# A change to a kernel

A Trainium2 kernel in raw Bass. Each change is traced through the code before it is run; then its result is given, and at the end why.

## The inputs

The reference program's inputs, by name, type and shape:

~~~text
x: float32 [1250, 128]
src: int32 [20000]
dst: int32 [20000]
edge_attr_50: float32 [20000, 50]
edge_weight: float32 [20000]
L0_gnn_f_w0: float32 [50, 128]
L0_gnn_f_b0: float32 [128]
L0_gnn_f_w1: float32 [128, 128]
L0_gnn_f_b1: float32 [128]
L0_gnn_f_w2: float32 [128, 128]
L0_gnn_f_b2: float32 [128]
L0_gnn_f_w3: float32 [128, 128]
L0_gnn_f_b3: float32 [128]
L0_gnn_lin1_w: float32 [128, 128]
L0_gnn_lin2_w: float32 [128, 128]
L0_gnn_lin2_b: float32 [128]
L0_gnn_lin_w: float32 [128, 128]
L0_gnn_lin_b: float32 [128]
~~~

## The kernel

This version passes the check below. Parts that the changes do not touch are left out, as marked.

~~~python
from contextlib import ExitStack
import concourse.bass as bass
from concourse import mybir
NODES, EDGES, FEAT, EDGE_FEAT = 1250, 20000, 128, 50
CUTOFF = 10.0
PI = 3.141592653589793
LN_EPS = 1e-5
TILE = 125
TILES = EDGES // TILE
TILES_PER_GROUP = 4
GROUP = TILE * TILES_PER_GROUP
GROUPS = EDGES // GROUP
PAIRS = GROUPS // 2
PAIR_TILES = 2 * TILES_PER_GROUP
ROWS = 128
NODE_CHUNKS = -(-NODES // ROWS)
NODES_PAD = NODE_CHUNKS * ROWS
FULL_CHUNKS = NODES // ROWS
REST = NODES - FULL_CHUNKS * ROWS
WINDOW = 64
MAX_PASSES = -(-NODES // WINDOW)
LAST_WINDOW = 2 * WINDOW
AGG_COLS = NODES + LAST_WINDOW
ODD_BASE = 64
RAW_GROUPS = 2
LN_STEPS = 8
GATHER_SLOTS = 8
TURN_PAIRS = 4
TURNS = PAIRS // TURN_PAIRS
LAST_TURN = TURNS - 1
LOAD_TURNS = PAIRS // 2
PICK_TILE = TILES_PER_GROUP - 1
FIRST_PICK = 3
PICKS = PAIRS - 1 - FIRST_PICK
def gathers_of(g):
    return TILES_PER_GROUP - (g % 2 and FIRST_PICK <= g // 2 < PAIRS - 1)
def uses_through(k):
    return k // TURN_PAIRS + (k % TURN_PAIRS > 0)
def gnn_layer(nc, lin1_xT, x_nodes, srcT, edge_tables, picked_src, dst_groups, edge_attrT, w_mlp, w_node, biases, row_b3, out):
    fp32 = mybir.dt.float32
    int32 = mybir.dt.int32
    bf16 = mybir.dt.bfloat16
    fp16 = mybir.dt.float16
    ALU = mybir.AluOpType
    ACT = mybir.ActivationFunctionType
    AX_X = mybir.AxisListType.X
    GELU = ACT.Gelu_apprx_tanh
    with ExitStack() as ctx:
        def sb(name, shape, dt=fp32):
            return ctx.enter_context(nc.sbuf_tensor(name, shape, dt))
        def sem(name):
            return ctx.enter_context(nc.semaphore(name))
        lin1_xT_sb = sb("lin1_xT_sb", [FEAT, FEAT + NODES_PAD])
        w_mlp_sb = sb("w_mlp_sb", [FEAT, 4, FEAT])
        w_node_sb = sb("w_node_sb", [FEAT, 2, FEAT])
        biases_sb = sb("biases_sb", [FEAT, 5])
        row_b3_sb = sb("row_b3_sb", [TILE, FEAT])
        xT_biased = sb("xT_biased", [FEAT, NODES_PAD])
        x_redo = sb("x_redo", [FEAT, LAST_WINDOW])
        xf_sb = sb("xf_sb", [ROWS, NODE_CHUNKS, FEAT])
        xf_dram = nc.dram_tensor("xf_dram", [NODES, FEAT], fp32, kind="Internal").ap()
# ... lines 62 to 74 left out
        lo_hi = sb("lo_hi", [GROUPS, 2])
        ident = sb("ident", [ROWS, ROWS])
        ones = sb("ones", [GROUPS, ROWS])
        diag = sb("diag", [GROUPS, 2, GROUPS])
        iota_i = sb("iota_i", [ROWS, MAX_PASSES * WINDOW], int32)
        iota_f = sb("iota_f", [ROWS, MAX_PASSES * WINDOW])
        lo_row = sb("lo_row", [1, GROUPS])
        last_lo = sb("last_lo", [ROWS, 1])
# ... lines 83 to 104 left out
        messages = sb("messages", [TILE, 4, TILES_PER_GROUP, FEAT])
        hit = sb("hit", [TILE, PAIR_TILES, WINDOW])
        onehot = sb("onehot", [TILE, 2, PAIR_TILES, WINDOW])
        hit_last = sb("hit_last", [TILE, PAIR_TILES, LAST_WINDOW])
        onehot_last = sb("onehot_last", [TILE, PAIR_TILES, LAST_WINDOW])
        aggT = sb("aggT", [FEAT, AGG_COLS])
        picked_i = sb("picked_i", [1, PICKS * TILE], int32)
# ... lines 112 to 117 left out
        nodeT = sb("nodeT", [FEAT, NODES_PAD])
        redoT = sb("redoT", [FEAT, LAST_WINDOW])
        stats = sb("stats", [ROWS, NODE_CHUNKS + 1, 6])
        mean_var = sb("mean_var", [ROWS, NODE_CHUNKS + 1, 2])
# ... lines 122 to 125 left out
        normed = sb("normed", [ROWS, NODE_CHUNKS, FEAT])
        normed_redo = sb("normed_redo", [LAST_WINDOW, FEAT])
        def bank(name):
            return ctx.enter_context(nc.psum_tensor(name, [128, 512], fp32))
# ... lines 130 to 139 left out
        out_bank = (ps23[1], ps_pick, ps1[0][:, 2 * FEAT:4 * FEAT])
        redo_bank = ps1[1][:, 0:LAST_WINDOW]
        out_redo = ps23[0][0:LAST_WINDOW, 0:FEAT]
        columns_bank = ps_agg[0:TILE, LAST_WINDOW:LAST_WINDOW + WINDOW]
        cut_from = LAST_WINDOW + WINDOW
        cut_bank = ps_agg[0:TILE, cut_from:cut_from + TILES]
        last_columns = ps_agg[0:TILE, cut_from + TILES:cut_from + TILES + LAST_WINDOW]
        def out_rows_of(c):
            k = c // 4
            return out_bank[k][:, (c - 4 * k) * FEAT:(c - 4 * k + 1) * FEAT]
# ... lines 150 to 197 left out
        last_base_ready = sem("last_base_ready")
        hit_done = sem("hit_done")
        message_done = sem("message_done")
        group_begun = sem("group_begun")
        scatter_done = sem("scatter_done")
# ... lines 203 to 214 left out
        node_gelu_done = sem("node_gelu_done")
        node3_done = sem("node3_done")
        ln_step = sem("ln_step")
        var_done = sem("var_done")
# ... lines 219 to 227 left out
        def _(sp):
            def load_edges(pair, slot):
                for b in range(2):
                    sp.dma_start(edge_in[b * ODD_BASE:b * ODD_BASE + EDGE_FEAT, slot, :],
                                 edge_attrT[bass.ds(pair, 1), b, :, :].rearrange("o f e -> (o f) e"))\
                        .then_inc(edge_loaded[slot], 16)
            sp.dma_start(src_idx[:, :], srcT).then_inc(src_loaded, 16)
            sp.dma_start(lin1_xT_sb[:, 0:x_split], lin1_xT[:, 0:x_split]).then_inc(x_first_loaded, 16)
            sp.dma_start(lin1_xT_sb[:, x_split:FEAT + NODES], lin1_xT[:, x_split:FEAT + NODES])\
                .then_inc(x_second_loaded, 16)
            sp.dma_start(tables[:, :, :], edge_tables).then_inc(tables_loaded, 16)
            load_edges(0, 0)
            load_edges(1, 1)
            xf_rows = xf_dram[0:FULL_CHUNKS * ROWS, :].rearrange("(c p) f -> p c f", p=ROWS)
            for k, (c0, c1) in enumerate(chunk_cuts):
                sp.wait_ge(xf_copied, k + 1)
                full = min(c1, FULL_CHUNKS)
                sp.dma_start(xf_rows[:, c0:full, :], xf_sb[:, c0:full, :]).then_inc(xf_stored, 16)
            sp.dma_start(xf_dram[FULL_CHUNKS * ROWS:NODES, :], xf_sb[0:REST, FULL_CHUNKS, :]).then_inc(xf_stored, 16)
            sp.wait_ge(passes_ready, 1)
            passes = sp.value_load(passes_i[0:1, 0:1], min_val=1, max_val=MAX_PASSES)
            sp.wait_ge(last_base_ready, 1)
            out_rows = out[0:FULL_CHUNKS * ROWS, :].rearrange("(c p) f -> p c f", p=ROWS)
            with sp.Fori(0, passes) as r:
                redo_row = sp.value_load(redo_col[0:1, bass.ds(r, 1)], min_val=0, max_val=NODES - LAST_WINDOW)
                with sp.Fori(0, LOAD_TURNS) as j:
                    next_even = sp.snap((j * 2 + 2) % PAIRS)
                    next_odd = sp.snap((j * 2 + 3) % PAIRS)
                    sp.wait_ge(l1_done, r * GROUPS + j * 4 + 2)
                    load_edges(next_even, 0)
                    sp.wait_ge(l1_done, r * GROUPS + j * 4 + 4)
                    load_edges(next_odd, 1)
                for k, (c0, c1) in enumerate(pieces):
                    sp.wait_ge(normed_done[k], r + 1)
                    full = min(c1, FULL_CHUNKS)
                    sp.dma_start(out_rows[:, c0:full, :], normed[:, c0:full, :]).then_inc(out_stored, 16)
                sp.dma_start(out[FULL_CHUNKS * ROWS:NODES, :], normed[0:REST, FULL_CHUNKS, :]).then_inc(out_stored, 16)
                sp.wait_ge(redo_normed, r + 1)
                sp.wait_ge(out_stored, r * 80 + 64)
                sp.sem_inc(pass_closed, 1)
                sp.dma_start(out[bass.ds(redo_row, LAST_WINDOW), :], normed_redo[:, :]).then_inc(out_stored, 16)
            for q in range(2):
                sp.wait_ge(edge_loaded[q], passes * (32 * LOAD_TURNS) + 32)
                sp.sem_inc(loads_drained, 1)
            sp.wait_ge(out_stored, passes * 80)
            sp.sem_inc(loads_drained, 1)
        @block.gpsimd
        def _(pool):
            nc.gpsimd.iota(iota_i[:, :], pattern=[[1, MAX_PASSES * WINDOW]], base=0, channel_multiplier=0)\
                .then_inc(consts_ready, 1)
            nc.gpsimd.memset(ones[:, :], 1.0).then_inc(consts_ready, 1)
            nc.gpsimd.memset(ident[:, :], 0.0).then_inc(consts_ready, 1)
            nc.gpsimd.iota(node_ids_i[:, :], pattern=[[ROWS, NODE_CHUNKS]], base=0, channel_multiplier=1)\
                .then_inc(consts_ready, 1)
            pool.wait_ge(consts_ready, 4)
            nc.gpsimd.affine_select(out=ident[:, :], in_=ident[:, :], compare_op=ALU.not_equal, fill=1.0,
                                    base=0, pattern=[[-1, ROWS]], channel_multiplier=1).then_inc(consts_ready, 1)
            pool.wait_ge(src_loaded, 16)
            for g in range(RAW_GROUPS):
                for t in range(TILES_PER_GROUP):
                    tile = g * TILES_PER_GROUP + t
                    nc.gpsimd.indirect_dma_start(
                        out=raw_x[:, g, t, :], out_offset=None, in_=x_nodes[:, :],
                        in_offset=bass.IndirectOffsetOnAxis(ap=src_idx[:, tile:tile + 1], axis=0),
                    ).then_inc(raw_landed[g], 16)
            pool.wait_ge(passes_ready, 1)
            passes = pool.value_load(passes_i[0:1, 0:1], min_val=1, max_val=MAX_PASSES)
            pool.wait_ge(xf_stored, 64)
            with pool.Fori(0, passes) as r:
                for g in range(RAW_GROUPS, GROUPS):
                    b = g % GATHER_SLOTS
                    ahead = g - (GATHER_SLOTS - 1) - (GATHER_SLOTS if g // 2 == TURN_PAIRS else 0)
                    pool.wait_ge(message_done, r * GROUPS + (message_credit + ahead))
                    pool.sem_inc(group_begun, 1)
                    for t in range(gathers_of(g)):
                        tile = g * TILES_PER_GROUP + t
                        nc.gpsimd.indirect_dma_start(
                            out=gathered[0:TILE, b, t, :], out_offset=None, in_=xf_dram[:, :],
                            in_offset=bass.IndirectOffsetOnAxis(ap=src_idx[0:TILE, tile:tile + 1], axis=0),
                        ).then_inc(gather_landed[b] if g < GROUPS - 1 else last_landed[t], 16)
        @block.scalar
        def _(act):
# ... lines 310 to 315 left out
            nc.scalar.activation(cosine[:, :], clamped[:, :], ACT.Sin, bias=half_pi[:, 0:1],
                                 scale=-PI / CUTOFF).then_inc(cosine_ready, 1)
            for k, (c0, c1) in enumerate(chunk_cuts):
                act.wait_ge(xf_product, k + 1)
                nc.scalar.activation(xf_sb[:, c0:c1, :], xf_bank[k][:, 0:(c1 - c0) * FEAT]
                                     .rearrange("p (c f) -> p c f", f=FEAT), ACT.Copy).then_inc(xf_copied, 1)
            nc.scalar.activation(act_scratch[:, 0:1], half_pi[:, 0:1], GELU)
            act.dma_start(w_node_sb[:, :, :], w_node).then_inc(late_loaded, 16)
            def gelu(out_ap, in_ap, layer, done):
                if layer is None:
                    nc.scalar.activation(out_ap, in_ap, GELU).then_inc(done, 1)
                else:
                    nc.scalar.activation(out_ap, in_ap, GELU, bias=biases_sb[:, layer:layer + 1]).then_inc(done, 1)
            act.wait_ge(w_loaded, 48)
            def gelu1(before, p, b):
                act.wait_ge(l1_done, before * (2 * TURN_PAIRS) + (2 * p + b + 1))
                gelu(h1[:, b, :], ps1[b][:, 0:GROUP], 0, act1_done)
            def gelu2(before, p, b):
                act.wait_ge(l2_done, before * (2 * TURN_PAIRS) + (2 * p + b + 1))
                gelu(h2[:, b, :], ps23[b][:, 0:GROUP], 1, act2_done)
            def gelu3(before, p, b):
                act.wait_ge(l3_done, before * (2 * TURN_PAIRS) + (2 * p + b + 1))
                gelu(h3[:, b, :], ps23[b][:, 0:GROUP], 2, act3_done)
            def gelu4(before, p, b):
                act.wait_ge(bias4_done, before * (2 * TURN_PAIRS) + (2 * p + b + bias4_credit + 1))
                slot = (2 * p + b) % 4
                gelu(h4[:, slot, :, :], pre4[:, slot, :, :], None, act4_done)
            def copy_raw(r, g):
                act.wait_ge(raw_turned, r * RAW_GROUPS + g + 1)
                nc.scalar.activation(raw_xT[:, g, :], ps_raw[g][:, :], ACT.Copy).then_inc(raw_copied, 1)
# ... lines 346 to 350 left out
            with act.Fori(0, passes) as r:
# ... lines 352 to 358 left out
                def pair(before, p):
                    gelu4(before, p - 1, 0)
                    gelu2(before, p, 0)
                    gelu2(before, p, 1)
                    gelu4(before, p - 1, 1)
                    gelu1(before, p + 1, 0)
                    gelu1(before, p + 1, 1)
                    if p == 1:
                        copy_raw(r, 0)
                        copy_raw(r, 1)
                    elif p == 3:
                        nc.scalar.activation(xT_biased[:, :], xT_sb, ACT.Identity, bias=biases_sb[:, 4:5])\
                            .then_inc(x_biased, 1)
                        act.wait_ge(last_base_ready, 1)
                        redo = act.value_load(redo_col[0:1, bass.ds(r, 1)], min_val=0, max_val=NODES - LAST_WINDOW)
                        nc.scalar.activation(x_redo[:, :], lin1_xT_sb[:, bass.ds(redo + FEAT, LAST_WINDOW)], ACT.Identity,
                                             bias=biases_sb[:, 4:5]).then_inc(x_biased, 1)
                    gelu3(before, p, 0)
                    gelu3(before, p, 1)
                for p in range(1, 2 * TURN_PAIRS):
                    pair(first, p)
                with act.Fori(1, LAST_TURN) as j:
                    for p in (4, 5, 6, 7):
                        pair(r * TURNS + j, p)
                last = r * TURNS + LAST_TURN
                gelu4(last, 3, 0)
                gelu4(last, 3, 1)
                def node_gelu(k):
                    n0, n1 = pieces[k][0] * ROWS, pieces[k][1] * ROWS
                    act.wait_ge(node2_done, r * 4 + (k + 1))
                    gelu(nodeT[:, n0:n1], node_bank[k][:, 0:n1 - n0], 3, node_gelu_done)
                def root(k, c0, c1):
                    act.wait_ge(var_done, r * 4 + (k + 1))
                    nc.scalar.activation(std[:, c0:c1].rearrange("p (c o) -> p c o", o=1), mean_var[:, c0:c1, 1:2],
                                         ACT.Sqrt, bias=eps[:, 0:1]).then_inc(std_done, 1)
                node_gelu(0)
# ... lines 395 to 405 left out
                act.wait_ge(node2_done, r * 4 + 4)
                gelu(redoT[:, :], redo_bank, 3, node_gelu_done)
                nc.scalar.activation(act_scratch[:, 1:2], half_pi[:, 0:1], ACT.Sqrt)
                root(3, NODE_CHUNKS, NODE_CHUNKS + 1)
                act.sem_inc(pass_closed, 1)
        @block.tensor
        def _(pe):
            pe.wait_ge(pad_zeroed, 1)
            for k, (c0, c1) in enumerate(chunk_cuts):
                if k == 0:
                    pe.wait_ge(x_first_loaded, 16)
                if k == 1:
                    pe.wait_ge(x_second_loaded, 16)
                for c in range(c0, c1):
                    last = nc.tensor.matmul(xf_bank[k][:, (c - c0) * FEAT:(c - c0 + 1) * FEAT],
                                            xT_sb[:, c * ROWS:(c + 1) * ROWS], lin1_sb, start=True, stop=True)
                last.then_inc(xf_product, 1)
            pe.wait_ge(consts_ready, 5)
            pe.wait_ge(diag_ready, 2)
            nc.tensor.matmul(ps_agg[:, 0:2 * GROUPS], ones[0:GROUPS, :],
                             diag[:, :, :].rearrange("p a g -> p (a g)"), start=True, stop=True).then_inc(rows_ready, 1)
            pe.wait_ge(w_loaded, 48)
            def layer1(loads, slot):
                pe.wait_ge(edge_loaded[slot], loads)
                for b in range(2):
                    rows = slice(b * ODD_BASE, b * ODD_BASE + EDGE_FEAT)
                    nc.tensor.matmul(ps1[b][:, 0:GROUP], w0[b], edge_in[rows, slot, :],
                                     start=True, stop=True).then_inc(l1_done, 1)
            layer1(32, 0)
            pe.wait_ge(passes_ready, 1)
            passes = pe.value_load(passes_i[0:1, 0:1], min_val=1, max_val=MAX_PASSES)
            with pe.Fori(0, passes) as r:
                def layer2(before, p, b):
                    pe.wait_ge(act1_done, before * (2 * TURN_PAIRS) + (2 * p + b + 1))
                    nc.tensor.matmul(ps23[b][:, 0:GROUP], w_mlp_sb[:, 1, :], h1[:, b, :],
                                     start=True, stop=True).then_inc(l2_done, 1)
                def layer3(before, p, b):
                    pe.wait_ge(act2_done, before * (2 * TURN_PAIRS) + (2 * p + b + 1))
                    nc.tensor.matmul(ps23[b][:, 0:GROUP], w_mlp_sb[:, 2, :], h2[:, b, :],
                                     start=True, stop=True).then_inc(l3_done, 1)
                def layer4(before, p, b):
                    g = before * (2 * TURN_PAIRS) + (2 * p + b)
                    pe.wait_ge(act3_done, g + 1)
                    pe.wait_ge(bias4_done, g + (bias4_credit - 1))
                    for t in range(TILES_PER_GROUP):
                        last = nc.tensor.matmul(ps4[b][0:TILE, t * FEAT:(t + 1) * FEAT],
                                                h3[:, b, t * TILE:(t + 1) * TILE], w_mlp_sb[:, 3, :],
                                                start=True, stop=True)
                    last.then_inc(l4_done, 1)
                def next_layer1(before, p):
                    layer1(before * (16 * TURN_PAIRS) + 32 * ((p + 1) // 2 + 1), (p + 1) % 2)
                def scatter_last(t):
                    b, tile = t // TILES_PER_GROUP, t % TILES_PER_GROUP
                    if t == 0:
                        pe.wait_ge(message_done, r * GROUPS + (GROUPS - 1 + message_credit))
                    elif b == 1 and tile < TILES_PER_GROUP - 1:
                        pe.wait_ge(last_message, r * (TILES_PER_GROUP - 1) + tile + 1)
                    elif b == 1:
                        pe.wait_ge(message_done, r * GROUPS + (GROUPS + message_credit))
                    ins = nc.tensor.matmul(ps_agg[:, 0:LAST_WINDOW], messages[:, 2 + b, tile, :], onehot_last[:, t, :],
                                           start=(t == 0), stop=(t == PAIR_TILES - 1))
                    if t == PAIR_TILES - 1:
                        ins.then_inc(scatter_done, 2)
                def scatter(before, p, b):
                    g, slot = before * (2 * TURN_PAIRS) + (2 * p + b), (2 * p + b) % 4
                    pe.wait_ge(message_done, g + (message_credit + 1))
                    pe.wait_ge(agg_added, before * (2 * TURN_PAIRS) + (2 * p + agg_credit))
                    for t in range(TILES_PER_GROUP):
                        last = nc.tensor.matmul(ps_agg[:, b * WINDOW:(b + 1) * WINDOW], messages[:, slot, t, :],
                                                onehot[:, p % 2, b * TILES_PER_GROUP + t, :],
                                                start=(t == 0), stop=(t == TILES_PER_GROUP - 1))
                    last.then_inc(scatter_done, 1)
                def turn_raw(g):
                    pe.wait_ge(raw_landed[g], 16 * TILES_PER_GROUP)
                    pe.wait_ge(agg_added, r * GROUPS + agg_credit)
                    pe.wait_ge(message_done, r * GROUPS + message_credit)
                    for t in range(TILES_PER_GROUP):
                        last = nc.tensor.matmul(ps_raw[g][:, t * ROWS:(t + 1) * ROWS], raw_x[:, g, t, :], ident[:, :],
                                                start=True, stop=True)
                    last.then_inc(raw_turned, 1)
                def lin1_raw(g):
                    pe.wait_ge(raw_copied, r * RAW_GROUPS + g + 1)
                    for t in range(TILES_PER_GROUP):
                        last = nc.tensor.matmul(ps_raw[g][:, t * FEAT:(t + 1) * FEAT],
                                                raw_xT[:, g, t * ROWS:(t + 1) * ROWS], lin1_sb, start=True, stop=True)
                    last.then_inc(raw_product, 1)
                def spread_pick_row(before, turn, p):
                    pe.wait_ge(picked_cast, r + 1)
                    pe.wait_ge(message_done, before * (2 * TURN_PAIRS) + (2 * p + message_credit))
                    nc.tensor.matmul(ps_pick[:, 3 * FEAT:3 * FEAT + TILE], ones_row[:, :],
                                     picked_f[0:1, bass.ds(turn * (TURN_PAIRS * TILE) + (p - FIRST_PICK) * TILE, TILE)],
                                     start=True, stop=True).then_inc(pick_row_done, 1)
                def pick_rows(turn, p):
                    pe.wait_ge(pick_ready, r * PICKS + turn * TURN_PAIRS + (p - FIRST_PICK + 1))
                    for c in range(NODE_CHUNKS):
                        last = nc.tensor.matmul(ps_pick[0:TILE, 0:3 * FEAT], pick[:, c, :],
                                                xf_parts[:, c, :, :].rearrange("p a f -> p (a f)"),
                                                start=(c == 0), stop=(c == NODE_CHUNKS - 1))
                    last.then_inc(pick_done, 1)
                def add_residual(k):
                    c0, c1 = pieces[k]
                    for c in range(c0, c1):
                        nc.tensor.matmul(out_rows_of(c), xT_biased[:, c * ROWS:(c + 1) * ROWS], ident[:, :],
                                         start=(c == c0), stop=False)
                def pair(before, turn, p, prologue):
                    if p == 1:
                        pe.wait_ge(parts_ready, 1)
                    layer4(before, p - 1, 0)
                    layer2(before, p, 0)
                    layer4(before, p - 1, 1)
                    layer2(before, p, 1)
                    next_layer1(before, p)
                    if p == 1:
                        turn_raw(0)
                        turn_raw(1)
                    elif p == 2:
                        lin1_raw(0)
                        lin1_raw(1)
                    elif p - 2 >= FIRST_PICK or not prologue:
                        pick_rows(turn, p - 2)
                    layer3(before, p, 0)
                    if p >= 2:
                        scatter(before, p - 2, 0)
                    layer3(before, p, 1)
                    if p - 1 >= FIRST_PICK or not prologue:
                        spread_pick_row(before, turn, p - 1)
                    if p >= 2:
                        scatter(before, p - 2, 1)
                pe.wait_ge(pass_closed, r * 3 + close_credit)
                first = r * TURNS
                layer2(first, 0, 0)
                layer2(first, 0, 1)
                next_layer1(first, 0)
                layer3(first, 0, 0)
                layer3(first, 0, 1)
                for p in range(1, 2 * TURN_PAIRS):
                    pair(first, 0, p, True)
                with pe.Fori(1, LAST_TURN) as j:
                    for p in (4, 5, 6, 7):
                        pair(r * TURNS + j, j, p, False)
                last = r * TURNS + LAST_TURN
                pick_rows(LAST_TURN, 2)
                layer4(last, 3, 0)
                pe.wait_ge(late_loaded, 16)
                pe.wait_ge(x_biased, r * 2 + 2)
                pe.wait_ge(last_base_ready, 1)
                redo = pe.value_load(redo_col[0:1, bass.ds(r, 1)], min_val=0, max_val=NODES - LAST_WINDOW)
                pe.wait_ge(act3_done, r * GROUPS + GROUPS)
                add_residual(0)
                scatter(last, 2, 0)
                layer4(last, 3, 1)
                scatter(last, 2, 1)
                add_residual(1)
                pe.wait_ge(agg_added, r * GROUPS + (GROUPS - 2 + agg_credit))
                pe.wait_ge(act1_done, r * GROUPS + (GROUPS + 2))
                def lin2(k):
                    n0, n1 = pieces[k][0] * ROWS, pieces[k][1] * ROWS
                    nc.tensor.matmul(node_bank[k][:, 0:n1 - n0], w_node_sb[:, 0, :], aggT[:, n0:n1],
                                     start=True, stop=True).then_inc(node2_done, 1)
                def lin(k):
                    c0, c1 = pieces[k]
                    pe.wait_ge(node_gelu_done, r * 4 + (k + 1))
                    if k == 2:
                        add_residual(2)
                    for c in range(c0, c1):
                        last = nc.tensor.matmul(out_rows_of(c), nodeT[:, c * ROWS:(c + 1) * ROWS], w_node_sb[:, 1, :],
                                                start=False, stop=(c == c1 - 1))
                    last.then_inc(node3_done, 1)
                lin2(0)
                lin2(1)
                lin2(2)
                lin(0)
                lin(1)
                lin(2)
                for t in range(TILES_PER_GROUP):
                    scatter_last(t)
                nc.tensor.matmul(out_redo, x_redo[:, :], ident[:, :], start=True, stop=False)
                for t in range(TILES_PER_GROUP, PAIR_TILES):
                    scatter_last(t)
                pe.wait_ge(agg_added, r * GROUPS + (GROUPS + agg_credit))
                nc.tensor.matmul(redo_bank, w_node_sb[:, 0, :], aggT[:, bass.ds(redo, LAST_WINDOW)],
                                 start=True, stop=True).then_inc(node2_done, 1)
                pe.wait_ge(node_gelu_done, r * 4 + 4)
                nc.tensor.matmul(out_redo, redoT[:, :], w_node_sb[:, 1, :], start=False, stop=True).then_inc(node3_done, 1)
        @block.vector
        def _(dve):
            steps = [0]
            def chain(ins):
                steps[0] += 1
                ins.then_inc(setup_step, 1)
                dve.wait_ge(setup_step, steps[0])
            nc.vector.memset(xT_sb[:, NODES:NODES_PAD], 0.0).then_inc(pad_zeroed, 1)
            nc.vector.memset(half_pi[:, :], PI / 2).then_inc(clamped_ready, 1)
            nc.vector.memset(eps[:, :], LN_EPS).then_inc(pass_closed, close_credit)
            nc.vector.memset(h4[:, 0, 0, :], 0.0).then_inc(message_done, message_credit)
            nc.vector.memset(h4[:, 1, 0, :], 0.0).then_inc(bias4_done, bias4_credit)
            chain(nc.vector.memset(aggT[:, :], 0.0))
            dve.wait_ge(groups_loaded, 16)
            chain(nc.vector.tensor_copy(dstg_f[:, :], dstg_i[:, :]))
            nc.vector.tensor_reduce(lo_hi[:, 0:1], dstg_f[:, :], axis=AX_X, op=ALU.min)
            chain(nc.vector.tensor_reduce(lo_hi[:, 1:2], dstg_f[:, :], axis=AX_X, op=ALU.max))
            dve.wait_ge(consts_ready, 5)
            nc.vector.tensor_scalar(diag[:, 0, :], ident[0:GROUPS, 0:GROUPS], lo_hi[:, 0:1], None, ALU.mult).then_inc(diag_ready, 1)
            nc.vector.tensor_scalar(diag[:, 1, :], ident[0:GROUPS, 0:GROUPS], lo_hi[:, 1:2], None, ALU.mult).then_inc(diag_ready, 1)
            dist = tables[0:TILE, 1, :].bitcast(fp32)
            dve.wait_ge(tables_loaded, 16)
            nc.vector.tensor_scalar(clamped[:, :], dist, 0.0, CUTOFF, ALU.max, ALU.min).then_inc(clamped_ready, 1)
            nc.vector.tensor_copy(iota_f[:, :], iota_i[:, :])
            nc.vector.tensor_copy(dst_f[:, :], tables[0:TILE, 0, :])
            nc.vector.tensor_scalar(not_above[:, :], dist, CUTOFF, None, ALU.is_le)
            chain(nc.vector.tensor_scalar(inside[:, :], dist, 0.0, 0.5, ALU.is_ge, ALU.mult))
            nc.vector.tensor_copy(node_ids[:, :], node_ids_i[:, :])
            dve.wait_ge(rows_ready, 1)
            starts = iota_f[0:1, :].rearrange("p (w n) -> p w n", n=WINDOW)[:, :, 0:1]
            nc.vector.tensor_copy(lo_row[:, :], ps_agg[0:1, 0:GROUPS])
            nc.vector.tensor_reduce(last_lo[:, :], ps_agg[:, GROUPS - 2:GROUPS], axis=AX_X, op=ALU.min)
# ... lines 622 to 625 left out
            chain(nc.vector.tensor_scalar(spans[:, GROUPS - 2:GROUPS], last_span[:, :].to_broadcast((1, 2)),
                                          float(WINDOW) / LAST_WINDOW, None, ALU.mult))
            chain(nc.vector.tensor_reduce(max_span[:, :], spans[:, :], axis=AX_X, op=ALU.max))
            chain(nc.vector.tensor_scalar(pass_needed[:, :], starts.rearrange("p w o -> p (w o)"), max_span[:, 0:1],
# ... lines 630 to 632 left out
            dve.wait_ge(xf_copied, 3)
            xf_whole = [xf_bank[k][:, 0:(c1 - c0) * FEAT].rearrange("p (c f) -> p c f", f=FEAT)
                        for k, (c0, c1) in enumerate(chunk_cuts)]
            parts = [[xf_parts[:, c0:c1, part, :] for c0, c1 in chunk_cuts] for part in range(3)]
            for k in range(3):
                last = nc.vector.tensor_copy(parts[0][k], xf_whole[k])
# ... lines 639 to 653 left out
                                    None, ALU.min)
            chain(nc.vector.tensor_scalar(last_base_raw[:, :], starts.rearrange("p w o -> p (w o)"),
                                          float(LAST_WINDOW) / WINDOW, last_lo[0:1, 0:1], ALU.mult, ALU.add))
            nc.vector.tensor_scalar(last_col[:, :], last_base_raw[:, :], float(NODES), None, ALU.min)
            nc.vector.tensor_scalar(redo_col[:, :], last_base_raw[:, :], float(NODES - LAST_WINDOW), None, ALU.min)\
                .then_inc(last_base_ready, 1)
            first_last = TILES - PAIR_TILES
            nc.vector.tensor_scalar(dst_rel[:, first_last:TILES], dst_f[:, first_last:TILES], last_lo[0:TILE, 0:1], None,
                                    ALU.subtract)
            chain(nc.vector.tensor_tensor(
                dst_rel[:, 0:first_last].rearrange("p (g t) -> p g t", t=TILES_PER_GROUP),
                dst_f[:, 0:first_last].rearrange("p (g t) -> p g t", t=TILES_PER_GROUP),
                ps_agg[0:TILE, 0:GROUPS - 2].rearrange("p (g o) -> p g o", o=1)
                .to_broadcast((TILE, GROUPS - 2, TILES_PER_GROUP)), ALU.subtract))
            nc.vector.tensor_tensor(inside[:, :], inside[:, :], not_above[:, :], ALU.mult).then_inc(agg_added, agg_credit)
            dve.wait_ge(cosine_ready, 1)
            chain(nc.vector.tensor_scalar(half_cos[:, :], cosine[:, :], 1.0, None, ALU.add))
            chain(nc.vector.tensor_tensor(cut[:, :], half_cos[:, :], inside[:, :], ALU.mult))
            dve.wait_ge(passes_ready, 1)
            passes = dve.value_load(passes_i[0:1, 0:1], min_val=1, max_val=MAX_PASSES)
            dve.wait_ge(w_loaded, 48)
            with dve.Fori(0, passes) as r:
                nodes = iota_f[0:TILE, bass.ds(r * WINDOW, WINDOW)]
                columns = columns_bank.rearrange("p (o n) -> p o n", o=1).to_broadcast((TILE, PAIR_TILES, WINDOW))
                def add_bias4(before, p, b):
                    dve.wait_ge(l4_done, before * (2 * TURN_PAIRS) + (2 * p + b + 1))
                    nc.vector.tensor_tensor(
                        pre4[:, (2 * p + b) % 4, :, :], ps4[b][0:TILE, :].rearrange("p (t f) -> p t f", f=FEAT),
                        row_b3_sb[:, :].rearrange("p (o f) -> p o f", o=1).to_broadcast((TILE, TILES_PER_GROUP, FEAT)),
                        ALU.add).then_inc(bias4_done, 1)
                def weigh_onehot(before, turn, p):
                    tiles = bass.ds(turn * (TURN_PAIRS * PAIR_TILES) + p * PAIR_TILES, PAIR_TILES)
                    dst = dst_rel[:, tiles].rearrange("p (t o) -> p t o", o=1).to_broadcast((TILE, PAIR_TILES, WINDOW))
                    factor = cut_bank[:, tiles].rearrange("p (t o) -> p t o", o=1).to_broadcast((TILE, PAIR_TILES, WINDOW))
                    nc.vector.tensor_tensor(hit[:, :, :], dst, columns, ALU.is_equal).then_inc(hit_done, 1)
                    dve.wait_ge(hit_done, before * TURN_PAIRS + (p + 1))
                    return nc.vector.tensor_tensor(onehot[:, p % 2, :, :], hit[:, :, :], factor, ALU.mult)
                def message(before, p, b, rows_of_x):
                    dve.wait_ge(act4_done, before * (2 * TURN_PAIRS) + (2 * p + b + 1))
                    slot = (2 * p + b) % 4
                    return nc.vector.tensor_tensor(messages[:, slot, :, :], h4[:, slot, :, :], rows_of_x, ALU.mult)
                def message_raw(g):
                    dve.wait_ge(raw_product, r * RAW_GROUPS + g + 1)
                    return message(first, 0, g, ps_raw[g][0:TILE, :].rearrange("p (t f) -> p t f", f=FEAT))
                def columns_to_psum():
                    dve.wait_ge(raw_used, r + 1)
                    dve.sem_inc(copies_begun, 1)
                    nc.vector.tensor_copy(columns_bank, nodes).then_inc(columns_copied, 1)
                    nc.vector.tensor_copy(cut_bank, cut[:, :]).then_inc(columns_copied, 1)
                    pass_start = iota_f[0:TILE, bass.ds(r * WINDOW, 1)]
                    nc.vector.tensor_scalar(last_columns, iota_f[0:TILE, 0:LAST_WINDOW], pass_start, pass_start,
                                            ALU.add, ALU.add).then_inc(columns_copied, 1)
                    dve.wait_ge(columns_copied, r * 3 + 3)
                last_tiles = slice(TILES - PAIR_TILES, TILES)
                last_shape = (TILE, PAIR_TILES, LAST_WINDOW)
                def hit_last_pair():
                    nc.vector.tensor_tensor(
                        hit_last[:, :, :], dst_rel[:, last_tiles].rearrange("p (t o) -> p t o", o=1).to_broadcast(last_shape),
                        last_columns.rearrange("p (o n) -> p o n", o=1).to_broadcast(last_shape), ALU.is_equal)\
                        .then_inc(hit_last_done, 1)
                def weigh_last_pair():
                    dve.wait_ge(hit_last_done, r + 1)
                    nc.vector.tensor_tensor(
                        onehot_last[:, :, :], hit_last[:, :, :],
                        cut_bank[:, last_tiles].rearrange("p (t o) -> p t o", o=1).to_broadcast(last_shape), ALU.mult)
                def landed(slot, turn, p, per_use, per_pass, extra):
                    dve.wait_ge(gather_landed[slot],
                                r * (per_use * per_pass + extra) + turn * per_use + (per_use * uses_through(p) + extra))
                def message_even(before, turn, p):
                    slot = 2 * p % GATHER_SLOTS
                    landed(slot, turn, p, 64, TURNS - (p % TURN_PAIRS == 0), 0)
                    message(before, p, 0, gathered[0:TILE, slot, :, :]).then_inc(message_done, 1)
                def sum_pick(turn, p, slot):
                    number = r * PICKS + turn * TURN_PAIRS + (p - FIRST_PICK + 1)
                    dve.wait_ge(pick_done, number)
                    nc.vector.tensor_reduce(
                        gathered[0:TILE, slot, PICK_TILE, :].rearrange("p (f o) -> p f o", o=1),
                        ps_pick[0:TILE, 0:3 * FEAT].rearrange("p (a f) -> p f a", f=FEAT),
                        axis=AX_X, op=ALU.add).then_inc(pick_summed, 1)
                    dve.wait_ge(pick_summed, number)
                def message_odd(before, turn, p, picked):
                    slot = (2 * p + 1) % GATHER_SLOTS
                    if picked:
                        sum_pick(turn, p, slot)
                    landed(slot, turn, p, 48, TURNS - (p % TURN_PAIRS in (0, TURN_PAIRS - 1)),
                           16 if 0 < p % TURN_PAIRS < FIRST_PICK else 0)
                    message(before, p, 1, gathered[0:TILE, slot, :, :]).then_inc(message_done, 1)
                def message_last(before, t):
                    if t == 0:
                        dve.wait_ge(act4_done, before * (2 * TURN_PAIRS) + 2 * TURN_PAIRS)
                    dve.wait_ge(last_landed[t], r * 16 + 16)
                    ins = nc.vector.tensor_tensor(messages[:, 3, t, :], h4[:, 3, t, :],
                                                  gathered[0:TILE, GATHER_SLOTS - 1, t, :], ALU.mult)
                    if t < TILES_PER_GROUP - 1:
                        ins.then_inc(last_message, 1)
                    else:
                        ins.then_inc(message_done, 1)
                def build_pick(turn, p):
                    dve.wait_ge(pick_row_done, r * PICKS + turn * TURN_PAIRS + (p - FIRST_PICK + 1))
                    row = ps_pick[:, 3 * FEAT:3 * FEAT + TILE].rearrange("p (o e) -> p o e", o=1)\
                        .to_broadcast((ROWS, NODE_CHUNKS, TILE))
                    ids = node_ids[:, :].rearrange("p (c o) -> p c o", o=1).to_broadcast((ROWS, NODE_CHUNKS, TILE))
                    nc.vector.tensor_tensor(pick[:, :, :], row, ids, ALU.is_equal).then_inc(pick_ready, 1)
                def add_windows(before, p):
                    cols = [dve.value_load(base_col[0:1, bass.ds(before * (2 * TURN_PAIRS) + (2 * p + b), 1)], min_val=0, max_val=NODES)
                            for b in range(2)]
                    for b in range(2):
                        dve.wait_ge(scatter_done, before * (2 * TURN_PAIRS) + (2 * p + 2))
                        dve.wait_ge(agg_added, before * (2 * TURN_PAIRS) + (agg_credit + 2 * p + b))
                        window = aggT[:, bass.ds(cols[b], WINDOW)]
                        nc.vector.tensor_tensor(window, window, ps_agg[:, b * WINDOW:(b + 1) * WINDOW], ALU.add).then_inc(agg_added, 1)
                def pair(before, turn, p, prologue):
                    add_bias4(before, p - 1, 0)
                    add_bias4(before, p - 1, 1)
                    if p == 2:
                        message_raw(0).then_inc(raw_used, 1)
                        columns_to_psum()
                        weigh_onehot(before, turn, 0).then_inc(message_done, 1)
                        message_raw(1).then_inc(message_done, 1)
                    else:
                        weigh_onehot(before, turn, p - 2)
                        if prologue and p == 4:
                            hit_last_pair()
                        elif prologue and p == 5:
                            weigh_last_pair()
                        message_even(before, turn, p - 2)
                        message_odd(before, turn, p - 2, p - 2 >= FIRST_PICK or not prologue)
                    if p - 1 >= FIRST_PICK or not prologue:
                        build_pick(turn, p - 1)
                    add_windows(before, p - 2)
                first = r * TURNS
                add_bias4(first, 0, 0)
                add_bias4(first, 0, 1)
                dve.wait_ge(picked_loaded, 16)
                nc.vector.memset(ones_row[:, :], 1.0)
                nc.vector.tensor_copy(picked_f[:, :], picked_i[:, :]).then_inc(picked_cast, 1)
                for p in range(2, 2 * TURN_PAIRS):
                    pair(first, 0, p, True)
                with dve.Fori(1, LAST_TURN) as j:
                    for p in (4, 5, 6, 7):
                        pair(r * TURNS + j, j, p, False)
                last = r * TURNS + LAST_TURN
                weigh_onehot(last, LAST_TURN, 2)
                message_even(last, LAST_TURN, 2)
                add_bias4(last, 3, 0)
                message_odd(last, LAST_TURN, 2, True)
                add_bias4(last, 3, 1)
                add_windows(last, 2)
                col = dve.value_load(last_col[0:1, bass.ds(r, 1)], min_val=0, max_val=NODES)
                ln = [0]
                def ln_chain(ins):
                    ln[0] += 1
                    ins.then_inc(ln_step, 1)
                    dve.wait_ge(ln_step, r * LN_STEPS + ln[0])
                def variance(k, c0, c1):
                    dve.wait_ge(node3_done, r * 4 + (k + 1))
                    for c in range(c0, c1):
                        ins = nc.vector.bn_stats(stats[:, c, :], out_redo if c == NODE_CHUNKS else out_rows_of(c))
                    ln_chain(ins)
                    dve.sem_inc(stats_seen, 1)
                    for c in range(c0, c1):
                        ins = nc.vector.bn_aggr(mean_var[:, c, :], stats[:, c, :])
                    ins.then_inc(var_done, 1)
                def invert(k, c0, c1):
                    dve.wait_ge(std_done, r * 4 + (k + 1))
                    ln_chain(nc.vector.reciprocal(rstd[:, c0:c1], std[:, c0:c1]))
                def negate_mean(c0, c1):
                    nc.vector.scalar_tensor_tensor(
                        shift[:, c0:c1].rearrange("p (c o) -> p c o", o=1), mean_var[:, c0:c1, 0:1], -1.0,
                        rstd[:, c0:c1].rearrange("p (c o) -> p c o", o=1), ALU.mult, ALU.mult).then_inc(shift_done, 1)
                def normalise(c):
                    return nc.vector.tensor_scalar(normed[:, c, :], out_rows_of(c),
                                                   mean_var[:, c, 0:1], rstd[:, c:c + 1], ALU.subtract, ALU.mult)
                message_even(last, LAST_TURN, 3)
                variance(0, *pieces[0])
                message_last(last, 0)
# ... lines 830 to 841 left out
                dve.wait_ge(agg_added, r * GROUPS + (GROUPS - 2 + agg_credit))
                window = aggT[:, bass.ds(col, LAST_WINDOW)]
                nc.vector.tensor_tensor(window, window, ps_agg[:, 0:LAST_WINDOW], ALU.add).then_inc(agg_added, 2)
                normalise(6)
                normalise(7).then_inc(normed_done[1], 1)
# ... lines 847 to 849 left out
                invert(3, NODE_CHUNKS, NODE_CHUNKS + 1)
                nc.vector.tensor_scalar(normed_redo[:, :], out_redo, mean_var[:, NODE_CHUNKS, 0:1],
                                        rstd[:, NODE_CHUNKS:NODE_CHUNKS + 1], ALU.subtract, ALU.mult)\
                    .then_inc(redo_normed, 1)
                dve.sem_inc(pass_closed, 1)
                assert ln[0] == LN_STEPS
_INS = ["lin1_xT", "x_nodes", "srcT", "edge_tables", "picked_src", "dst_groups", "edge_attrT", "w_mlp", "w_node", "biases",
        "row_b3"]
def kernel(**inputs):
# ... lines 859 to 863 left out
    def per_edge(a):
        return np.pad(a.reshape(TILES, TILE).T, ((0, ROWS - TILE), (0, 0)))
# ... lines 866 to 868 left out
    data = {
        "lin1_xT": np.concatenate([w["lin1_w"], get["x"].T], axis=1), "x_nodes": get["x"],
        "srcT": per_edge(get["src"]),
        "edge_tables": np.stack([per_edge(get["dst"]), per_edge(get["edge_weight"]).view(np.int32)], axis=1),
        "picked_src": get["src"].reshape(PAIRS, PAIR_TILES, TILE)[FIRST_PICK:PAIRS - 1, PAIR_TILES - 1].reshape(1, PICKS * TILE),
        "dst_groups": get["dst"].reshape(GROUPS, GROUP),
        "edge_attrT": get["edge_attr_50"].reshape(PAIRS, 2, GROUP, EDGE_FEAT).transpose(0, 1, 3, 2),
        "w_mlp": np.stack([w0, w["f_w1"], w["f_w2"], w["f_w3"]], axis=1),
        "w_node": np.stack([w["lin2_w"], w["lin_w"]], axis=1),
        "biases": np.stack([w["f_b0"], w["f_b1"], w["f_b2"], w["lin2_b"], w["lin_b"]], axis=1),
        "row_b3": w["f_b3"].reshape(1, FEAT),
    }
    nc = bacc.Bacc("TRN2", target_bir_lowering=False, num_devices=1)
    arrays, args = {}, []
    for name in _INS:
        a = np.ascontiguousarray(data[name])
        arrays[f"in_{name}"] = a
        args.append(nc.dram_tensor(f"in_{name}", a.shape, mybir.dt.from_np(a.dtype), kind="ExternalInput").ap())
    args.append(nc.dram_tensor("out_0", (NODES, FEAT), mybir.dt.float32, kind="ExternalOutput").ap())
# ... lines 888 to 891 left out
~~~

## The check

Each version is built for the chip and then run in the instruction-level simulator with its race detector on. The run must end, and the outputs must be finite and agree with the reference within bounds. A version can fail by a data race, a semaphore race, a deadlock, NaN or inf, wrong values, a read of memory that it has not written, or a refusal by the build. The simulator fills memory that was never written with NaN and refuses most reads of bytes that still belong to an earlier tile.

## Change 1, to the kernel above

~~~diff
--- before.py
+++ after.py
@@ -17,9 +17,9 @@
 NODES_PAD = NODE_CHUNKS * ROWS
 FULL_CHUNKS = NODES // ROWS
 REST = NODES - FULL_CHUNKS * ROWS
-WINDOW = 64
+WINDOW = 32
 MAX_PASSES = -(-NODES // WINDOW)
-LAST_WINDOW = 2 * WINDOW
+LAST_WINDOW = 4 * WINDOW
 AGG_COLS = NODES + LAST_WINDOW
 ODD_BASE = 64
 RAW_GROUPS = 2
@@ -506,7 +506,7 @@
                     c0, c1 = pieces[k]
                     for c in range(c0, c1):
                         nc.tensor.matmul(out_rows_of(c), xT_biased[:, c * ROWS:(c + 1) * ROWS], ident[:, :],
-                                         start=(c == c0), stop=False)
+                                         start=(c == c0), stop=(c == c1 - 1))
                 def pair(before, turn, p, prologue):
                     if p == 1:
                         pe.wait_ge(parts_ready, 1)
@@ -569,7 +569,7 @@
                         add_residual(2)
                     for c in range(c0, c1):
                         last = nc.tensor.matmul(out_rows_of(c), nodeT[:, c * ROWS:(c + 1) * ROWS], w_node_sb[:, 1, :],
-                                                start=False, stop=(c == c1 - 1))
+                                                start=True, stop=True)
                     last.then_inc(node3_done, 1)
                 lin2(0)
                 lin2(1)
@@ -579,14 +579,14 @@
                 lin(2)
                 for t in range(TILES_PER_GROUP):
                     scatter_last(t)
-                nc.tensor.matmul(out_redo, x_redo[:, :], ident[:, :], start=True, stop=False)
+                nc.tensor.matmul(out_redo, x_redo[:, :], ident[:, :], start=True, stop=True)
                 for t in range(TILES_PER_GROUP, PAIR_TILES):
                     scatter_last(t)
                 pe.wait_ge(agg_added, r * GROUPS + (GROUPS + agg_credit))
                 nc.tensor.matmul(redo_bank, w_node_sb[:, 0, :], aggT[:, bass.ds(redo, LAST_WINDOW)],
                                  start=True, stop=True).then_inc(node2_done, 1)
                 pe.wait_ge(node_gelu_done, r * 4 + 4)
-                nc.tensor.matmul(out_redo, redoT[:, :], w_node_sb[:, 1, :], start=False, stop=True).then_inc(node3_done, 1)
+                nc.tensor.matmul(out_redo, redoT[:, :], w_node_sb[:, 1, :], start=True, stop=True).then_inc(node3_done, 1)
         @block.vector
         def _(dve):
             steps = [0]
~~~

### Trace

1. Hunks in order.
 - Constants: `WINDOW` 64 to 32, `LAST_WINDOW = 4 * WINDOW` (still 128). This touches `MAX_PASSES`, `hit`, `onehot`, `columns_bank`, `cut_bank`, `last_columns`, the `iota_f` slices, the pass count and the `aggT` windows of `add_windows`.
 - `add_residual`: `stop=False` becomes `stop=(c == c1 - 1)`, on the three `out_bank` regions.
 - `lin(k)`: `start=False, stop=(c == c1 - 1)` becomes `start=True, stop=True`, same regions.
 - `out_redo` identity matmul: `stop=False` becomes `stop=True`.
 - `out_redo` second matmul: `start=False` becomes `start=True`.

2. Sizes. `MAX_PASSES` = ceil(1250/32) = 40, and 40*32 = 1280, equal to the earlier 20*64. `iota_i` and `iota_f` keep their shape. `AGG_COLS` stays 1378. `hit` and `onehot` shrink.

3. Does the `ps_agg` layout still fit and stay disjoint? Scatter uses columns 0:32 and 32:64; `scatter_last` uses 0:128. `columns_bank` is 128:160, `cut_from` is 160, `cut_bank` 160:320, `last_columns` 320:448. All lie below 512, and `columns_bank`, `cut_bank` and `last_columns` overlap neither each other nor columns 0:128. `nodes = iota_f[0:TILE, bass.ds(r * WINDOW, WINDOW)]` is 32 wide, matching `columns_bank`. Legal.

4. How many passes run? 500 edges per group at about 16 edges per node span roughly 31 nodes if the edges are sorted by destination, so some group probably exceeds 32 and two passes probably run. The lines that finish `pass_needed` and `passes_i` are left out. Trip 0 has lower bounds such as `r * GROUPS`, and trip 1 adds 40. Per pass `out_stored` gains four stores plus the redo store, 5*16 = 80, matching `r * 80 + 64` and `passes * 80`. `pass_closed` gains one each from SP, ACT and DVE, matching `r * 3 + close_credit`. The last trip, r = 1 if there are two, ends at 160 on `out_stored`. The printed counts hold for several passes.

5. Does the last pair agree with itself across passes? `last_columns` adds `pass_start` twice: r*32*2 = 64r. The base uses `float(LAST_WINDOW) / WINDOW` = 4, so starts*4 = 128r. Formerly both were 128r; now pass 1 compares columns 64..191 while adding into a window at `last_lo` + 128. Thus relative nodes 64..127 are matched twice, the second time added at an offset of 128 rather than 64. Under sorted destinations the last 1000 edges span about 63 nodes, so `last_lo` is about 1187 and the pass-1 base is clipped by `float(NODES)` to 1250. Those stray sums fall in `aggT` columns from 1250 on, past the real nodes. This is a real inconsistency, but on such data it reaches no output row; it would reach one only with a lower `last_lo`.

6. Bounds: the window at 1250 plus 128 ends at 1378 = `AGG_COLS`. `redo_col` is at most 1122, and `redo + FEAT` + 128 stays inside `lin1_xT_sb`. In bounds.

7. What does `lin` now leave in PSUM? `add_residual(0)` and `add_residual(1)` run before `lin2`, and `add_residual(2)` inside `lin(2)`. Each writes `xT_biased` transposed, x plus the `lin_b` bias, into `out_rows_of(c)`. Then `lin(k)` writes the same `out_rows_of(c)` for each c with `start=True`. The Trainium skill's PSUM page says a matmul with the first flag clears the written bits over the bank and overwrites its own output, where one without it adds where the bit is set. So for c = 0, a middle c and c = 9 alike, the residual is replaced by `nodeT.T @ lin_w`. Clearing the bank's bits does not delete the neighbours' data, and each neighbour is itself overwritten in turn.

8. Does anything add the residual back? `variance` reads `out_rows_of(c)` into `bn_stats`, and `normalise(c)` subtracts the mean and multiplies by `rstd` on the same bank. Neither visible reader touches `xT_biased`. Some `normalise` calls are left out, but the helper is printed. The residual is gone from the normalised rows, and layer norm cannot hide a missing per-feature x.

9. `out_redo`: the `x_redo` identity matmul writes it, then `redoT` with `start=True` overwrites it. Those 128 rows lose the residual too, so the redo store does not repair rows 1122..1249.

10. Could a race or NaN come sooner? The flags change no wait; PE matmuls complete in issue order, and the `node3_done` increment still sits on the last writer. All columns read are written, so nothing is NaN. Redo stores of pass 0 against row stores of pass 1 might be ordered by left-out lines; no printed line proves a fault. The `stop` flags have no effect on hardware.

11. Weighing: the lost residual is certain on every schedule and for every pass count. The `last_columns` mismatch is second and data dependent. The forecast is a run that ends with finite outputs missing x plus bias before normalisation, failing the comparison.

Verdict before the run: it gives wrong values (chance of passing: 2 in 100).

### Result

The version deadlocked.

~~~text
DeadlockException: Deadlock detected!
simulate(): machine quiescent with 11 timeline(s) still parked — deadlock:
  Core 0: DVE waits for an instruction of its own.
  The program has branches, so an instruction said to be still to come may never run.
  Core 0: DVE is stuck at I-2169 (TensorTensor, kernel.py:690): hit_done (Sem145) is 20 and must be >= 21. DVE I-2163 (TensorTensor, kernel.py:688) adds 1 on each pass of its loop, and DVE is stuck in that loop at I-2169; 10 more instructions would add to it.
  Core 0: SP is stuck at I-3136 (FusedRegOps, just before kernel.py:231): l1_done (Sem134) is 48 and must be >= 50. PE I-1230 (Matmult, kernel.py:432) adds 1 on each pass of its loop, and PE is stuck in that loop at I-1330; 23 more instructions would add to it.
  Core 0: ACT is stuck at I-905 (Activation, kernel.py:328): l3_done (Sem136) is 45 and must be >= 46. PE I-1233 (Matmult, kernel.py:444) adds 1 on each pass of its loop, and PE is st
~~~

## Trying a fix

DVE waits at line 690 for `hit_done` 21 and has 20. `weigh_onehot` runs for pairs 0 to 18, so a pass adds 19, yet `before * TURN_PAIRS` advances 20. In pass 1, pair 0 reaches 19 + 1 against 5 * 4 + 1. `WINDOW = 32` set this off, likely by requiring a second pass. SP (`l1_done` 48 of 50) and ACT (`l3_done` 45 of 46) wait on PE behind it; the message is cut in ACT's line. The wait needs `r * (PAIRS - 1)`; an extra increment would only pad it. Steps 5, 7 and 9 hold: `last_columns` needs factor four, and the residual groups must stay open and be added to. The redo store also needs ordering before the next pass's stores, which SP's wait at pass start supplies.

~~~diff
--- before.py
+++ after.py
@@ -250,4 +250,5 @@
             out_rows = out[0:FULL_CHUNKS * ROWS, :].rearrange("(c p) f -> p c f", p=ROWS)
             with sp.Fori(0, passes) as r:
+                sp.wait_ge(out_stored, r * 80)
                 redo_row = sp.value_load(redo_col[0:1, bass.ds(r, 1)], min_val=0, max_val=NODES - LAST_WINDOW)
                 with sp.Fori(0, LOAD_TURNS) as j:
@@ -507,5 +508,5 @@
                     for c in range(c0, c1):
                         nc.tensor.matmul(out_rows_of(c), xT_biased[:, c * ROWS:(c + 1) * ROWS], ident[:, :],
-                                         start=(c == c0), stop=(c == c1 - 1))
+                                         start=(c == c0), stop=False)
                 def pair(before, turn, p, prologue):
                     if p == 1:
@@ -570,5 +571,5 @@
                     for c in range(c0, c1):
                         last = nc.tensor.matmul(out_rows_of(c), nodeT[:, c * ROWS:(c + 1) * ROWS], w_node_sb[:, 1, :],
-                                                start=True, stop=True)
+                                                start=False, stop=(c == c1 - 1))
                     last.then_inc(node3_done, 1)
                 lin2(0)
@@ -580,5 +581,5 @@
                 for t in range(TILES_PER_GROUP):
                     scatter_last(t)
-                nc.tensor.matmul(out_redo, x_redo[:, :], ident[:, :], start=True, stop=True)
+                nc.tensor.matmul(out_redo, x_redo[:, :], ident[:, :], start=True, stop=False)
                 for t in range(TILES_PER_GROUP, PAIR_TILES):
                     scatter_last(t)
@@ -587,5 +588,5 @@
                                  start=True, stop=True).then_inc(node2_done, 1)
                 pe.wait_ge(node_gelu_done, r * 4 + 4)
-                nc.tensor.matmul(out_redo, redoT[:, :], w_node_sb[:, 1, :], start=True, stop=True).then_inc(node3_done, 1)
+                nc.tensor.matmul(out_redo, redoT[:, :], w_node_sb[:, 1, :], start=False, stop=True).then_inc(node3_done, 1)
         @block.vector
         def _(dve):
@@ -687,5 +688,5 @@
                     factor = cut_bank[:, tiles].rearrange("p (t o) -> p t o", o=1).to_broadcast((TILE, PAIR_TILES, WINDOW))
                     nc.vector.tensor_tensor(hit[:, :, :], dst, columns, ALU.is_equal).then_inc(hit_done, 1)
-                    dve.wait_ge(hit_done, before * TURN_PAIRS + (p + 1))
+                    dve.wait_ge(hit_done, r * (PAIRS - 1) + turn * TURN_PAIRS + (p + 1))
                     return nc.vector.tensor_tensor(onehot[:, p % 2, :, :], hit[:, :, :], factor, ALU.mult)
                 def message(before, p, b, rows_of_x):
@@ -702,6 +703,7 @@
                     nc.vector.tensor_copy(cut_bank, cut[:, :]).then_inc(columns_copied, 1)
                     pass_start = iota_f[0:TILE, bass.ds(r * WINDOW, 1)]
-                    nc.vector.tensor_scalar(last_columns, iota_f[0:TILE, 0:LAST_WINDOW], pass_start, pass_start,
-                                            ALU.add, ALU.add).then_inc(columns_copied, 1)
+                    nc.vector.scalar_tensor_tensor(last_columns, pass_start.to_broadcast((TILE, LAST_WINDOW)),
+                                                   float(LAST_WINDOW) / WINDOW, iota_f[0:TILE, 0:LAST_WINDOW],
+                                                   ALU.mult, ALU.add).then_inc(columns_copied, 1)
                     dve.wait_ge(columns_copied, r * 3 + 3)
                 last_tiles = slice(TILES - PAIR_TILES, TILES)
~~~

The `hit_done` threshold now equals the 19 increments of each pass, and both matmul pairs add the residual again. `last_columns` steps by 128, as the last base does. SP's new wait asks only for stores already issued, so it adds no circular wait. The main risk is another count or memory order in left-out lines that only a second pass exercises; the broadcast input of the new `last_columns` instruction is a smaller one. Chance of passing: 75 in 100.

The patched version passed the check.

The run confirms the counts and values of at least two passes for the edits together, not on a chip; no hunk was tested alone. The `hit_done` wait cures the deadlock. The flag lines give up that part of the change. "must stay open" is unproven on hardware for `stop`, which has no effect there. "needs ordering" guesses that no left-out line orders the stores; if one does, SP's wait adds order that the stores do not need.

## Why change 1 failed

The deciding rule is the code's own arithmetic: the threshold of a wait inside a repeated loop may advance per trip by at most what one trip adds, or it is in the end never reached; if it advances by less, later trips may pass it too early. `weigh_onehot` skips the last pair, which `hit_last_pair` and `hit_last_done` serve, while its wait counted all `PAIRS`. The increment it lacked is later on the same DVE queue.

The passing kernel has the same wait. Its pass count is not printed, but a second pass would have met the same 20 against 21, so with `WINDOW = 64` its passing run made one pass, in which the numbers agree. Restoring that constant alone would merely hide the fault.

An unreachable semaphore value would hang a chip too; the skill's hang page names unsatisfiable waits as a cause.

The trace in hindsight. The forecast was wrong. Step 4 went wrong: having foreseen two passes, it closed with "The printed counts hold for several passes" after counting only `out_stored` and `pass_closed`. No step counted `hit_done`. Setting the calls of `weigh_onehot` in one pass beside the stride of its wait would have shown the shortfall.

Step 10 checked whether the flags change a wait and glanced at the order of stores across two passes, but not whether a second pass breaks an old wait. Step 11 therefore ranked an end-of-pass value fault first.

The lost residual of steps 7 to 9 follows from the skill's PSUM rule, but its values were not run to a comparison: the deadlock came first, and the patched version adds the residual again. The 64r against 128r mismatch of step 5 is real arithmetic, and the patched version mends it too, so no run shows whether it reaches an output row. That step's `last_lo` of about 1187 is an assumption about data.

To carry over. When a changed constant can make an outer loop run a second trip, count every semaphore's increments per trip and compare them with the stride its waits use, including waits that the diff does not touch.
